# A change to a kernel

A Trainium2 kernel in raw Bass. Each change is traced through the code before it is run; then its result is given, and at the end why.

## The inputs

From the reference program:

~~~python
kernel_name = 'mk_conv_attn_hybrid_d2_conv_nchw256_r4_436eb7'
~~~

The reference program's inputs, by name, type and shape:

~~~text
x: float32 [16, 64, 16, 16]
L0_conv_W1: float32 [64, 64]
L0_conv_b1: float32 [64]
L0_conv_Wl: float32 [9, 256, 128]
L0_conv_bl: float32 [9, 128]
L0_conv_Wr: float32 [9, 256, 128]
L0_conv_Wf: float32 [128, 256]
L0_conv_bf: float32 [256]
L0_conv_W2: float32 [64, 64]
L0_conv_b2: float32 [64]
L1_attn_W_in: float32 [64, 256]
L1_attn_b_in: float32 [256]
L1_attn_W_conv: float32 [128, 128]
L1_attn_b_conv: float32 [128]
L1_attn_A_log: float32 [128, 16]
L1_attn_W_bc: float32 [128, 32]
L1_attn_b_bc: float32 [32]
L1_attn_W_dt: float32 [128, 128]
L1_attn_b_dt: float32 [128]
L1_attn_W_out: float32 [128, 64]
L1_attn_b_out: float32 [64]
L1_ffn_Wr: float32 [64, 8]
L1_ffn_br: float32 [8]
L1_ffn_ln_g: float32 [8, 64]
L1_ffn_ln_b: float32 [8, 64]
L1_ffn_W1: float32 [8, 64, 256]
L1_ffn_b1: float32 [8, 256]
L1_ffn_W2: float32 [8, 256, 64]
L1_ffn_b2: float32 [8, 64]
~~~

## The kernel

This version passes the check below. Parts that the changes do not touch are left out, as marked.

~~~python
import concourse.bass as bass
from concourse import mybir
from contextlib import ExitStack
B, D, HW = 16, 64, 256
HALF = B // 2
G = HALF
T = 2 * HW
HID, NODES, NE = 128, 64, 9
NODE = {"A": (0, 32), "B": (32, 48), "C": (48, 64)}
EDGES = [("A", "B"), ("B", "A"), ("A", "C"), ("C", "A"), ("B", "C"), ("C", "B"), ("A", "A"), ("B", "B"), ("C", "C")]
INNER, ST = 128, 16
BLK = INNER // ST
NBLK = INNER // BLK
SLOTS = NBLK // 2
CHUNKS = 4
EXP, FH = 8, 256
KC = FH // 128
NROWS = EXP * KC + NE + 2 + 1 + 1 + 1 + EXP + 1 + EXP + EXP
EPS = 1e-5
R, _at = {}, 0
for _name, _n in (("b1", EXP * KC), ("bl", NE), ("b_in", 2), ("b_conv", 1), ("b_dt", 1),
                  ("b_out", 1), ("b2", EXP), ("cb2", 1), ("ln_g", EXP), ("ln_b", EXP)):
    R[_name] = _at
    _at += _n
assert _at == NROWS
SEMS = """ld_x0 ld_x1 ld_rows ld_wgn ld_wr ld_wl ld_wf ld_wssm ld_ffn ld_dup
gn_stat gn_agg gn_avg gn_dev gn_dsq gn_var gn_ln gn_rs gn_out
k_zero k_ident k_sel k_misc k_selu k_selw k_mask k_cw1 bbx bbcol
ht_mm ht_ev mu_ready wrs_ready o_mm c_mm bls_ready c_ev r_add r_ready out_mm out_ev y_mm res_ready
prep1 cols_ev wmt_ev a_exp a_neg a_selx prep2 wz_hi wz_lo bz b1c wbr ffn_g ffn_h ffn_l
cen1 sq1 var1 ln1 rs1 xn1 xh1 xl1 z_mm g_mm xc sg
dtz_mm b_mm c_rep_mm sp_abs sp_exp sp_ln sp_relu cs dt u dt_out u_out dt_in0 dt_in1 dt_in2 dt_in3 u_in0 u_in1 u_in2 u_in3 col0 aexp
bm scan cm ysum
yg po t1 cen2 sq2 var2 ln2 rs2 r2 vq lnq rq tn xn2 xh2 xl2
lg lgb m1 dd ex s1 ms1 o1 e2 m2 s2 s2r ms2 o2 den rden num wt vhi vlo wtr wtc wb_mm wb
f1 gl f2 me acc out_sem""".split()
def rep(ap, axis, n):
    v = ap.unsqueeze(axis)
    return v.broadcast_to([*v.shape[:axis], n, *v.shape[axis + 1:]])
def build(nc, x, cW1, cb1, Wl, bl, Wr, Wf, bf, cW2, cb2, W_in, b_in, W_conv, b_conv, A_log, W_bc, b_bc,
          W_dt, b_dt, W_out, b_out, fWr, fbr, ln_g, ln_b, W1, b1, W2, b2, out):
    fp32, f32r = mybir.dt.float32, mybir.dt.float32r
    ALU = mybir.AluOpType
    ACT = mybir.ActivationFunctionType
    AX = mybir.AxisListType.X
    dt_dram = nc.dram_tensor("dt_scratch", (2, BLK, NBLK, T), fp32, kind="Internal").ap()
    u_dram = nc.dram_tensor("u_scratch", (2, BLK, NBLK, T), fp32, kind="Internal").ap()
    ctx = ExitStack()
    with ctx:
        def sb(name, shape, dt=fp32):
            return ctx.enter_context(nc.sbuf_tensor(name, shape, dt))
        S = {n: ctx.enter_context(nc.semaphore(n)) for n in SEMS}
        def since(eng, name, count):
            if count <= 0:
                return
            eng.wait_ge(S[name], count)
        def so_far(g, ahead):
            return min(g + ahead, G)
        res = sb("res", [128, HALF * HW])
# ... lines 60 to 67 left out
        blsum = sb("blsum", [128, 3])
        cT = sb("cT", [128, 3, B])
        ident = sb("ident", [128, 128])
        cen_m = sb("cen_m", [128, 128])
        avg_m = sb("avg_m", [128, 128])
        pair_m = sb("pair_m", [128, 128])
        gsel = sb("gsel", [128, NBLK])
        mask8 = sb("mask8", [128, BLK])
        selS = sb("selS", [128, 4, 32])
        selW = sb("selW", [32, EXP, 128], f32r)
        rank = sb("rank", [128, 4, EXP])
        epst = sb("epst", [128, 1])
        onet = sb("onet", [128, 1])
        cols = sb("cols", [128, NROWS])
        bbc = sb("bbc", [2, ST])
        bbx = sb("bbx", [2, ST, BLK])
        bbcol = sb("bbcol", [128, 2])
        Wins = sb("Wins", [128, 2 * INNER])
        WmT2 = sb("WmT2", [128, 2, 64])
        WzH = sb("WzH", [128, 128], f32r)
        WzL = sb("WzL", [128, 128], f32r)
        WgH = sb("WgH", [128, 128], f32r)
        WgL = sb("WgL", [128, 128], f32r)
        bz = sb("bz", [128, 1])
        Als = sb("Als", [128, ST])
# ... lines 93 to 111 left out
        rl = sb("rl", [128, T])
        u = rl
        dts = sb("dts", [128, 2, T])
        Cs = sb("Cs", [128, 2, T])
        av = sb("av", [128, NBLK, T])
        ub = sb("ub", [128, NBLK, T])
        RING = 6
        hs = sb("hs", [128, RING, 2, T])
        ygs = sb("ygs", [128, T])
        t1 = sb("t1s", [128, 2, HW])
        sq2 = sb("sq2s", [128, HW])
        rs2 = sb("rs2s", [128, HW])
        r2s = sb("r2s", [128, HW])
        vqs = sb("vqs", [128, HW])
        rqs = sb("rqs", [128, HW])
        tns = sb("tns", [128, HW])
        xnt2 = sb("xnt2", [64, T])
        X2 = sb("X2", [128, T], f32r)
        rt = sb("rt", [128, 12, 4, EXP])
        rv = sb("rv", [128, 8, 4])
        vv = sb("vv", [128, 2, 2, 2, EXP])
        wT = sb("wT", [32, HW], f32r)
        wbs = sb("wbs", [128, EXP, HW])
        hb = sb("hb", [128, 4, T])
        mes = sb("mes", [128, 4, HW])
        acc = sb("accs", [128, 2, HW])
        def within(buf, at, shape):
            n = 1
            for d in shape:
                n *= d
            names = "abcd"[:len(shape)]
            view = buf[:, at:at + n]
            if len(shape) > 1:
                view = view.rearrange("p (" + " ".join(names) + ") -> p " + " ".join(names), **dict(zip(names[1:], shape[1:])))
            return view, at + n
# ... lines 147 to 165 left out
        P = ctx.enter_context(nc.psum_tensor("P", [128, 8, 512], fp32))
        BB = 2
        XD, XA, XB, XC, YS = 3, 4, 5, 6, 7
        v = nc.vector
        a_ = nc.scalar
        pe = nc.tensor
        gp = nc.gpsimd
        def node_edges(t):
            return [i for i, (_, d) in enumerate(EDGES) if d == t]
# ... lines 175 to 194 left out
        def sp_out(sp_, g, p):
            sp_.wait_ge(S["acc"], EXP * (g + 1))
            for h in range(2):
                sp_.dma_start(ov[h, :, g:g + 1, :], acc[64 * h:64 * h + 64, p:p + 1, :]).then_inc(S["out_sem"], 16)
# ... lines 199 to 214 left out
            def row(name, ap, off=0):
                sp_.dma_start(rows[R[name] + off:R[name] + off + ap.shape[0], 0:ap.shape[-1]], ap).then_inc(S["ld_rows"], 16)
# ... lines 217 to 245 left out
        def step_input(eng, by, g, p):
            eng.wait_ge(S["sp_ln"], g + 1)
            eng.wait_ge(S["sp_relu"], g + 1)
            since(eng, "dt_out", 16 * (g - 1))
            by.tensor_tensor(dts[:, p, :], rl[:, :], sp[:, :], ALU.add).then_inc(S["dt"], 1)
            eng.wait_ge(S["dt"], g + 1)
            by.tensor_tensor(u[:, :], dts[:, p, :], xc[:, p, :], ALU.mult).then_inc(S["u"], 1)
        def pool_restart(eng, g, c):
            eng.wait_ge(S[f"dt_in{c}"], 16 * (g + 1))
            gp.memset(av[:, 4 * c:4 * c + 4, :].rearrange("p m (h f) -> p m h f", h=2)[:, :, :, 0:1], 0.0).then_inc(S["col0"], 1)
        def pool_slot(eng, g, p, n):
            eng.wait_ge(S["scan"], SLOTS * g + n + 1)
            if n == 0:
                eng.wait_ge(S["cs"], g + 1)
            at = (SLOTS * g + n) % RING
            gp.tensor_tensor(hs[:, at, :, :], hs[:, at, :, :],
                             rep(Cs[:, p, :], 1, 2), ALU.mult).then_inc(S["cm"], 1)
        def pool_acc(eng, g, p, e):
            eng.wait_ge(S["me"], EXP * g + e + 1)
            if e == 0:
                since(eng, "out_sem", 32 * g)
                prev = t1[:, p, :]
            else:
                eng.wait_ge(S["acc"], EXP * g + e)
                prev = acc[:, p, :]
            gp.tensor_tensor(acc[:, p, :], prev, mes[:, e % 4, :], ALU.add).then_inc(S["acc"], 1)
        @block.gpsimd
        def _(eng):
            gp.memset(cW1bd[:, :], 0.0).then_inc(S["k_cw1"], 1)
            gp.memset(ident[:, :], 0.0).then_inc(S["k_zero"], 1)
            gp.memset(avg_m[:, :], 0.0).then_inc(S["k_zero"], 1)
            gp.memset(cW2bd[:, :], 0.0).then_inc(S["k_zero"], 1)
            gp.memset(Wrt[:, :, :], 0.0).then_inc(S["k_zero"], 1)
            gp.memset(pair_m[:, :], 0.5).then_inc(S["k_zero"], 1)
            gp.memset(gsel[:, :], 1.0).then_inc(S["k_zero"], 1)
            gp.memset(selWf[:, :, :, :], 0.0).then_inc(S["k_zero"], 1)
            gp.memset(selS[:, :, :], 0.0).then_inc(S["k_zero"], 1)
            eng.wait_ge(S["k_zero"], 8)
            for h in range(2):
                gp.memset(avg_m[64 * h:64 * h + 64, 64 * h:64 * h + 64], 1.0 / D).then_inc(S["k_misc"], 1)
            eng.wait_ge(S["k_misc"], 2)
            gp.affine_select(out=ident[:, :], in_=ident[:, :], compare_op=ALU.not_equal, fill=1.0, base=0,
                             pattern=[[-1, 128]], channel_multiplier=1).then_inc(S["k_ident"], 1)
            pv = pair_m[:, :].rearrange("p (a b) -> p a b", b=2)
            gp.affine_select(out=pv, in_=pv, compare_op=ALU.is_ge, fill=0.0, base=0,
                             pattern=[[-2, 64], [0, 2]], channel_multiplier=1).then_inc(S["k_sel"], 1)
            gp.affine_select(out=gsel[:, :], in_=gsel[:, :], compare_op=ALU.is_ge, fill=0.0, base=0,
                             pattern=[[-BLK, NBLK]], channel_multiplier=1).then_inc(S["k_sel"], 1)
            gp.affine_select(out=selWf[:, :, :, :], in_=selWf[:, :, :, :], compare_op=ALU.not_equal, fill=1.0, base=0,
                             pattern=[[-1, EXP], [-2 * EXP, 2], [0, 64]], channel_multiplier=1).then_inc(S["k_sel"], 1)
            eng.wait_ge(S["k_sel"], 3)
            gp.affine_select(out=pv, in_=pv, compare_op=ALU.is_ge, fill=0.0, base=1,
                             pattern=[[2, 64], [0, 2]], channel_multiplier=-1).then_inc(S["k_sel"], 1)
            gp.affine_select(out=gsel[:, :], in_=gsel[:, :], compare_op=ALU.is_ge, fill=0.0, base=BLK - 1,
                             pattern=[[BLK, NBLK]], channel_multiplier=-1).then_inc(S["k_sel"], 1)
            gp.affine_select(out=selWf[:, :, :, :], in_=selWf[:, :, :, :], compare_op=ALU.not_equal, fill=1.0, base=-EXP,
                             pattern=[[-1, EXP], [-2 * EXP, 2], [0, 64]], channel_multiplier=1).then_inc(S["k_sel"], 1)
            gp.memset(epst[:, :], EPS).then_inc(S["k_misc"], 1)
            gp.memset(onet[:, :], 1.0).then_inc(S["k_misc"], 1)
            for e in range(EXP):
                gp.memset(rank[:, :, e:e + 1], float(EXP - e)).then_inc(S["k_misc"], 1)
            eng.wait_ge(S["k_ident"], 1)
            gp.tensor_tensor(cen_m[:, :], ident[:, :], avg_m[:, :], ALU.subtract).then_inc(S["k_misc"], 1)
            eng.wait_ge(S["ld_wr"], 32)
            for ti, t in enumerate("ABC"):
                e0, e1, e2 = node_edges(t)
                gp.tensor_tensor(Wrsum[:, ti], Wrs_raw[:, e0], Wrs_raw[:, e1], ALU.add).then_inc(S["wrs_ready"], 1)
            eng.wait_ge(S["wrs_ready"], 3)
            for ti, t in enumerate("ABC"):
                gp.tensor_tensor(Wrsum[:, ti], Wrsum[:, ti], Wrs_raw[:, node_edges(t)[2]], ALU.add).then_inc(S["wrs_ready"], 1)
            eng.wait_ge(S["ld_ffn"], 32)
            eng.wait_ge(S["cols_ev"], 1)
            gp.tensor_tensor(W1g[:, :, :], W1r[:, :, :], rep(cols[:, R["ln_g"]:R["ln_g"] + EXP], 2, FH),
                             ALU.mult).then_inc(S["ffn_g"], 1)
            eng.wait_ge(S["ffn_h"], 1)
            gp.tensor_tensor(W1L[:, :, :], W1g[:, :, :], W1H[:, :, :], ALU.subtract).then_inc(S["ffn_l"], 1)
            for c in range(2):
                pool_restart(eng, 0, c)
            def body(i, p, nxt, nxt2, prev):
                q = 1 - p
                def weighted(lo):
                    if prev is not None:
                        for e in range(lo, lo + 2):
                            pool_acc(eng, prev, q, e)
                pool_slot(eng, i, p, 0)
                if nxt is not None:
                    step_input(eng, gp, nxt, q)
                pool_restart(eng, i, 2)
                pool_slot(eng, i, p, 1)
                pool_slot(eng, i, p, 2)
                pool_restart(eng, i, 3)
                pool_slot(eng, i, p, 3)
                weighted(0)
                pool_slot(eng, i, p, 4)
                weighted(2)
                pool_slot(eng, i, p, 5)
                weighted(4)
                pool_slot(eng, i, p, 6)
                pool_slot(eng, i, p, 7)
                if nxt is not None:
                    pool_restart(eng, nxt, 0)
                    pool_restart(eng, nxt, 1)
                weighted(6)
# ... lines 349 to 352 left out
        def act_lnA1(eng, g, bank=XD):
            eng.wait_ge(S["cen1"], g + 1)
            since(eng, "var1", g)
            a_.activation(sq[:, :], P[:, bank, 0:HW], ACT.Square).then_inc(S["sq1"], 1)
        def act_lnA2(eng, g, bank=XD):
            eng.wait_ge(S["var1"], g + 1)
            since(eng, "xn1", 2 * g)
            a_.activation(rs[:, :], P[:, bank, HW:T], ACT.Ln, bias=epst[:, 0:1]).then_inc(S["ln1"], 1)
            eng.wait_ge(S["ln1"], g + 1)
            a_.activation(rs[:, :], rs[:, :], ACT.Exp, scale=-0.5).then_inc(S["rs1"], 1)
        def act_siluz(eng, g):
            eng.wait_ge(S["z_mm"], g + 1)
            since(eng, "c_rep_mm", g - 1)
            since(eng, "b_mm", g - 1)
            since(eng, "u", g - 1)
            a_.activation(xc[:, g % 2, :], P[:, XA, :], ACT.Silu, bias=bz[:, 0:1]).then_inc(S["xc"], 1)
        def act_silug(eng, g):
            eng.wait_ge(S["g_mm"], g + 1)
            since(eng, "yg", g - 2)
            a_.activation(sg[:, g % 3, :], P[:, XC, :], ACT.Silu, bias=cols[:, R["b_in"] + 1:R["b_in"] + 2]).then_inc(S["sg"], 1)
        def act_abs(eng, g):
            eng.wait_ge(S["dtz_mm"], g + 1)
            since(eng, "dt", g)
            a_.activation(sp[:, :], P[:, XA, :], ACT.Abs, bias=cols[:, R["b_dt"]:R["b_dt"] + 1]).then_inc(S["sp_abs"], 1)
        def act_softplus(eng, g):
            eng.wait_ge(S["sp_abs"], g + 1)
            a_.activation(sp[:, :], sp[:, :], ACT.Exp, scale=-1.0).then_inc(S["sp_exp"], 1)
            eng.wait_ge(S["sp_exp"], g + 1)
            a_.activation(sp[:, :], sp[:, :], ACT.Ln, bias=onet[:, 0:1]).then_inc(S["sp_ln"], 1)
        def act_c(eng, g, p):
            eng.wait_ge(S["c_rep_mm"], g + 1)
            since(eng, "cm", SLOTS * (g - 1))
            a_.activation(Cs[:, p, :], P[:, XC, :], ACT.Identity, bias=bbcol[:, 1:2]).then_inc(S["cs"], 1)
        def act_decay(eng, g, lo, hi):
            for m in range(lo, hi):
                if m % 4 == 0:
                    eng.wait_ge(S[f"dt_in{m // 4}"], 16 * (g + 1))
                steps = av[:, m, :].rearrange("p (h f) -> p h f", h=2)[:, :, 1:HW]
                a_.activation(steps, steps, ACT.Exp, scale=Aneg[:, m:m + 1]).then_inc(S["aexp"], 1)
        def act_lnF1(eng, g):
            eng.wait_ge(S["cen2"], g + 1)
            since(eng, "var2", g)
            a_.activation(sq2[:, :], P[:, XB, 0:HW], ACT.Square).then_inc(S["sq2"], 1)
        def act_lnF2(eng, g):
            eng.wait_ge(S["var2"], g + 1)
            since(eng, "tn", g)
            since(eng, "r2", g)
            a_.activation(rs2[:, :], P[:, XB, HW:T], ACT.Ln, bias=epst[:, 0:1]).then_inc(S["ln2"], 1)
            eng.wait_ge(S["ln2"], g + 1)
            a_.activation(rs2[:, :], rs2[:, :], ACT.Exp, scale=-0.5).then_inc(S["rs2"], 1)
            eng.wait_ge(S["rs2"], g + 1)
            since(eng, "vq", g)
            a_.activation(r2s[:, :], rs2[:, :], ACT.Square).then_inc(S["r2"], 1)
        def act_lnF3(eng, g):
            eng.wait_ge(S["vq"], g + 1)
            since(eng, "xn2", 2 * g)
            a_.activation(rqs[:, :], vqs[:, :], ACT.Ln, bias=epst[:, 0:1]).then_inc(S["lnq"], 1)
            eng.wait_ge(S["lnq"], g + 1)
            a_.activation(rqs[:, :], rqs[:, :], ACT.Exp, scale=-0.5).then_inc(S["rq"], 1)
        def act_router(eng, g):
            eng.wait_ge(S["dd"], g + 1)
            a_.activation(rt[:, 2], rt[:, 1], ACT.Exp).then_inc(S["ex"], 1)
        def act_wt(eng, g):
            eng.wait_ge(S["wtr"], 2 * (g + 1))
            since(eng, "wb_mm", EXP * g)
            a_.activation(wT[:, :], P[0:32, XD, 0:HW], ACT.Copy).then_inc(S["wtc"], 1)
        def act_wb(eng, g, r):
            eng.wait_ge(S["wb_mm"], EXP * g + 2 * r + 2)
            if r == 0:
                since(eng, "me", EXP * g)
            a_.activation(wbs[:, 2 * r:2 * r + 2, :].rearrange("p e f -> p (e f)"), P[:, YS, :], ACT.Copy).then_inc(S["wb"], 1)
        def act_gelu(eng, g, p):
            for r in (2 * p, 2 * p + 1):
                eng.wait_ge(S["f1"], EXP * KC * g + r + 1)
                since(eng, "f2", EXP * KC * g + max(r - 3, 0))
                a_.activation(hb[:, r % 4, :], P[:, (XA, XB)[r % 2], :], ACT.Gelu, bias=b1c[:, r:r + 1]).then_inc(S["gl"], 1)
        @block.scalar
        def _(eng):
            for ap, src, sem in ((Wcv[:, :], W_conv, "ld_wssm"), (Als[:, :], A_log, "ld_wssm"), (Wins[0:64, :], W_in, "ld_wssm"),
                                 (Wins[64:128, :], W_in, "ld_wssm"), (Wbcs[:, :], W_bc, "ld_wssm"), (Wdts[:, :], W_dt, "ld_wssm"),
                                 *((Wouts[32 * q:32 * q + 32, :], W_out.rearrange("(c q e) n -> q c e n", c=4, q=4)[q], "ld_wssm") for q in range(4))):
                eng.dma_start(ap, src).then_inc(S[sem], 16)
            a_.preload_act_table_set("natural_log_exp_and_others")
            eng.wait_ge(S["k_misc"], 3)
            eng.wait_ge(S["gn_var"], 1)
            a_.activation(gvar[:, :], P[:, 0, 2 * HALF:3 * HALF], ACT.Ln, bias=epst[:, 0:1]).then_inc(S["gn_ln"], 1)
            eng.wait_ge(S["gn_ln"], 1)
            a_.activation(grs[:, :], gvar[:, :], ACT.Exp, scale=-0.5).then_inc(S["gn_rs"], 1)
            eng.wait_ge(S["prep1"], 4)
            eng.wait_ge(S["wmt_ev"], 2)
            a_.activation(Aexp[:, :], P[:, 7, 192:192 + NBLK], ACT.Exp).then_inc(S["a_exp"], 1)
            eng.wait_ge(S["ffn_g"], 1)
            a_.activation(W1H[:, :, :], W1g[:, :, :], ACT.Copy).then_inc(S["ffn_h"], 1)
            eng.wait_ge(S["r_add"], 3)
            for b in (0, HALF // 2):
                part = rT[:, :, :].rearrange("p (h b) n -> p h b n", h=2)[:, :, b:b + HALF // 2, :]
                a_.activation(part, part, ACT.Relu, scale=1.0 / 3.0).then_inc(S["r_ready"], 1)
            def body(i, p, nxt, nxt2, prev):
                q = 1 - p
                if nxt2 is not None:
                    act_lnA1(eng, nxt2)
                act_decay(eng, i, 4, 5)
                if nxt2 is not None:
                    act_lnA2(eng, nxt2)
                act_decay(eng, i, 5, 6)
                if prev is not None:
                    act_lnF1(eng, prev)
                act_decay(eng, i, 6, 7)
                if prev is not None:
                    act_lnF2(eng, prev)
                if nxt is not None:
                    act_c(eng, nxt, q)
                if prev is not None:
                    act_lnF3(eng, prev)
                    act_router(eng, prev)
                act_decay(eng, i, 7, 11)
                if prev is not None:
                    act_wt(eng, prev)
                act_decay(eng, i, 11, NBLK)
                if prev is not None:
                    a_.preload_act_table_set("gelu_and_others")
                    for n in range(EXP):
                        act_gelu(eng, prev, n)
                        if n < EXP // 2:
                            act_wb(eng, prev, n)
                if nxt2 is not None:
                    a_.preload_act_table_set("silu_and_others")
                    act_siluz(eng, nxt2)
                    act_silug(eng, nxt2)
                a_.preload_act_table_set("natural_log_exp_and_others")
                if nxt is not None:
                    act_decay(eng, nxt, 0, 2)
                if nxt2 is not None:
                    act_abs(eng, nxt2)
                    act_softplus(eng, nxt2)
                if nxt is not None:
                    act_decay(eng, nxt, 2, 4)
# ... lines 490 to 499 left out
            act_lnA2(eng, 1)
            a_.preload_act_table_set("silu_and_others")
            act_siluz(eng, 1)
            act_silug(eng, 1)
            a_.preload_act_table_set("natural_log_exp_and_others")
            act_abs(eng, 1)
            act_softplus(eng, 1)
            act_decay(eng, 0, 0, 4)
            for i in range(G):
                body(i, i % 2, i + 1 if i + 1 < G else None, i + 2 if i + 2 < G else None, i - 1 if i > 0 else None)
            act_lnF1(eng, G - 1)
            act_lnF2(eng, G - 1)
            act_lnF3(eng, G - 1)
            act_router(eng, G - 1)
            a_.preload_act_table_set("gelu_and_others")
            for n in range(EXP):
                act_gelu(eng, G - 1, n)
                if n == 0:
                    act_wt(eng, G - 1)
                if n < EXP // 2:
                    act_wb(eng, G - 1, n)
        ring = P[:, 0:2, :]
        def dve_slot(eng, g, n):
            c = n // 2
            if n == 0:
                eng.wait_ge(S["b_mm"], g + 1)
            if n % 2 == 0:
                eng.wait_ge(S[f"u_in{c}"], 16 * (g + 1))
            since(eng, "scan", SLOTS * g + n)
            v.scalar_tensor_tensor(out=ring, in0=rep(P[:, BB, :], 1, 2), scalar=bbcol[:, 0:1], in1=ub[:, 2 * n:2 * n + 2, :],
                                   op0=ALU.add, op1=ALU.mult).then_inc(S["bm"], 1)
            eng.wait_ge(S["bm"], SLOTS * g + n + 1)
            eng.wait_ge(S["aexp"], NBLK * g + 2 * n + 2)
            if n % 2 == 0:
                eng.wait_ge(S["col0"], CHUNKS * g + c + 1)
            since(eng, "ysum", 4 * g + n // 2 + 1 - RING // 2)
            v.tensor_tensor_scan(hs[:, (SLOTS * g + n) % RING].rearrange("p a t -> p (a t)"), av[:, 2 * n:2 * n + 2, :].rearrange("p a t -> p (a t)"),
                                 ring.rearrange("p a t -> p (a t)"), 0.0, ALU.mult, ALU.add).then_inc(S["scan"], 1)
        def dve_xn(eng, g, bank=XD):
            eng.wait_ge(S["rs1"], g + 1)
            since(eng, "xl1", g)
            for h in range(2):
                q = slice(64 * h, 64 * h + 64)
                v.tensor_tensor(xnt[:, HW * h:HW * h + HW], P[q, bank, 0:HW], rs[q, :], ALU.mult).then_inc(S["xn1"], 1)
        def dve_xsplit(eng, g):
            eng.wait_ge(S["xn1"], 2 * (g + 1))
            since(eng, "g_mm", g)
            v.tensor_copy(Xs[0:64, :], xnt[:, :]).then_inc(S["xh1"], 1)
            eng.wait_ge(S["xh1"], g + 1)
            v.tensor_tensor(Xs[64:128, :], xnt[:, :], Xs[0:64, :], ALU.subtract).then_inc(S["xl1"], 1)
        def dve_relu(eng, g):
            bdt = cols[:, R["b_dt"]:R["b_dt"] + 1]
            eng.wait_ge(S["sp_abs"], g + 1)
            since(eng, "u_out", 16 * g)
            v.tensor_scalar(rl[:, :], P[:, XA, :], bdt, 0.0, ALU.add, ALU.max).then_inc(S["sp_relu"], 1)
        def dve_gate(eng, g):
            eng.wait_ge(S["ysum"], 4 * (g + 1))
            eng.wait_ge(S["sg"], g + 1)
            since(eng, "po", g)
            v.tensor_tensor(ygs[:, :], P[:, YS, :], sg[:, g % 3, :], ALU.mult).then_inc(S["yg"], 1)
        def dve_t1(eng, g, p):
            eng.wait_ge(S["po"], g + 1)
            v.scalar_tensor_tensor(out=t1[:, p, :], in0=P[:, XC, 0:HW], scalar=cols[:, R["b_out"]:R["b_out"] + 1],
                                   in1=res[:, slice(g * HW, g * HW + HW)], op0=ALU.add, op1=ALU.add).then_inc(S["t1"], 1)
        def dve_lnF(eng, g):
            eng.wait_ge(S["rs2"], g + 1)
            since(eng, "lg", g)
            since(eng, "xn2", 2 * g)
            v.tensor_tensor(tns[:, :], P[:, XB, 0:HW], rs2[:, :], ALU.mult).then_inc(S["tn"], 1)
            eng.wait_ge(S["r2"], g + 1)
            since(eng, "lnq", g)
            v.tensor_tensor(vqs[:, :], P[:, XB, HW:T], r2s[:, :], ALU.mult).then_inc(S["vq"], 1)
        def dve_xn2(eng, g):
            eng.wait_ge(S["rq"], g + 1)
            eng.wait_ge(S["tn"], g + 1)
            since(eng, "xl2", g)
            for h in range(2):
                q = slice(64 * h, 64 * h + 64)
                v.tensor_tensor(xnt2[:, HW * h:HW * h + HW], tns[q, :], rqs[q, :], ALU.mult).then_inc(S["xn2"], 1)
            eng.wait_ge(S["xn2"], 2 * (g + 1))
            since(eng, "f1", EXP * KC * g)
            v.tensor_copy(X2[0:64, :], xnt2[:, :]).then_inc(S["xh2"], 1)
            eng.wait_ge(S["xh2"], g + 1)
            v.tensor_tensor(X2[64:128, :], xnt2[:, :], X2[0:64, :], ALU.subtract).then_inc(S["xl2"], 1)
        def dve_router1(eng, g):
            eng.wait_ge(S["lg"], 2 * (g + 1))
            since(eng, "dd", g)
            v.tensor_tensor(rt[:, 0], P[:, XB, 0:4 * EXP].rearrange("p (c e) -> p c e", e=EXP),
                            rep(brs[:, :], 1, 4), ALU.add).then_inc(S["lgb"], 1)
            eng.wait_ge(S["lgb"], g + 1)
            v.tensor_reduce(rv[:, 0], rt[:, 0], AX, ALU.max).then_inc(S["m1"], 1)
            eng.wait_ge(S["m1"], g + 1)
            since(eng, "ex", g)
            v.tensor_tensor(rt[:, 1], rt[:, 0], rep(rv[:, 0], 2, EXP), ALU.subtract).then_inc(S["dd"], 1)
        def dve_router2(eng, g):
            bc = lambda k: rep(rv[:, k], 2, EXP)
            eng.wait_ge(S["ex"], g + 1)
            v.scalar_tensor_tensor(out=rt[:, 3], in0=rt[:, 2], scalar=1.0, in1=rank[:, :, :], op0=ALU.is_ge, op1=ALU.mult).then_inc(S["s1"], 1)
            eng.wait_ge(S["s1"], g + 1)
            v.tensor_reduce(rv[:, 1], rt[:, 3], AX, ALU.max).then_inc(S["ms1"], 1)
            eng.wait_ge(S["ms1"], g + 1)
            v.tensor_tensor(rt[:, 4], rt[:, 3], bc(1), ALU.is_equal).then_inc(S["o1"], 1)
            eng.wait_ge(S["o1"], g + 1)
            v.scalar_tensor_tensor(out=rt[:, 5], in0=rt[:, 4], scalar=-2.0, in1=rt[:, 2], op0=ALU.mult, op1=ALU.add).then_inc(S["e2"], 1)
            eng.wait_ge(S["e2"], g + 1)
            v.tensor_reduce(rv[:, 2], rt[:, 5], AX, ALU.max).then_inc(S["m2"], 1)
            eng.wait_ge(S["m2"], g + 1)
            v.tensor_tensor(rt[:, 6], rt[:, 5], bc(2), ALU.is_equal).then_inc(S["s2"], 1)
            v.tensor_scalar(rv[:, 4], rv[:, 2], 1.0, None, ALU.add).then_inc(S["den"], 1)
            eng.wait_ge(S["s2"], g + 1)
            v.tensor_tensor(rt[:, 7], rt[:, 6], rank[:, :, :], ALU.mult).then_inc(S["s2r"], 1)
            eng.wait_ge(S["den"], g + 1)
            v.reciprocal(rv[:, 5], rv[:, 4]).then_inc(S["rden"], 1)
            eng.wait_ge(S["s2r"], g + 1)
            v.tensor_reduce(rv[:, 3], rt[:, 7], AX, ALU.max).then_inc(S["ms2"], 1)
            eng.wait_ge(S["ms2"], g + 1)
            v.tensor_tensor(rt[:, 8], rt[:, 7], bc(3), ALU.is_equal).then_inc(S["o2"], 1)
            eng.wait_ge(S["o2"], g + 1)
            v.tensor_tensor(rt[:, 9], rt[:, 8], bc(2), ALU.mult).then_inc(S["num"], 1)
            eng.wait_ge(S["num"], g + 1)
            v.tensor_tensor(rt[:, 10], rt[:, 9], rt[:, 4], ALU.add).then_inc(S["wt"], 1)
            eng.wait_ge(S["wt"], g + 1)
            eng.wait_ge(S["rden"], g + 1)
            v.tensor_tensor(rt[:, 11], rt[:, 10], bc(5), ALU.mult).then_inc(S["vhi"], 1)
            eng.wait_ge(S["vhi"], 2 * g + 1)
            w4 = rt[:, 11].rearrange("p (q h) e -> p q h e", h=2)
            since(eng, "wtr", 2 * g)
            v.tensor_copy(vv[:, :, :, 0, :].bitcast(f32r), w4).then_inc(S["vhi"], 1)
            eng.wait_ge(S["vhi"], 2 * g + 2)
            v.tensor_tensor(vv[:, :, :, 1, :], w4, vv[:, :, :, 0, :], ALU.subtract).then_inc(S["vlo"], 1)
        def dve_expert(eng, g, e):
            if e % 2 == 0:
                eng.wait_ge(S["f2"], EXP * KC * g + 2 * KC * (e // 2 + 1))
                eng.wait_ge(S["wb"], EXP // 2 * g + e // 2 + 1)
            since(eng, "acc", EXP * g + max(e - 3, 0))
            v.scalar_tensor_tensor(out=mes[:, e % 4, :], in0=P[:, (XC, XD)[e // 2 % 2], HW * (e % 2):HW * (e % 2) + HW],
                                   scalar=cols[:, R["b2"] + e:R["b2"] + e + 1], in1=wbs[:, e, :],
                                   op0=ALU.add, op1=ALU.mult).then_inc(S["me"], 1)
        @block.vector
        def _(eng):
# ... lines 640 to 652 left out
            eng.wait_ge(S["gn_dev"], 2)
            v.tensor_tensor(gdev[:, 0, :], gdev[:, 0, :], gdev[:, 0, :], ALU.mult).then_inc(S["gn_dsq"], 1)
            eng.wait_ge(S["gn_dsq"], 1)
            v.tensor_tensor(gdev[:, 1, :], gdev[:, 0, :], mv[:, :, 1], ALU.add).then_inc(S["gn_dsq"], 1)
            eng.wait_ge(S["gn_rs"], 1)
            for b in range(HALF):
                v.tensor_scalar(gn[:, b, :], rv3[:, b, :], gmean[:, b:b + 1], grs[:, b:b + 1], ALU.subtract, ALU.mult).then_inc(S["gn_out"], 1)
            eng.wait_ge(S["k_ident"], 1)
            v.tensor_reduce(mask8[:, :], ident[:, :].rearrange("p (j e) -> p e j", e=BLK), AX, ALU.add).then_inc(S["k_mask"], 1)
            eng.wait_ge(S["ld_wssm"], 160)
            eng.wait_ge(S["k_mask"], 1)
            v.tensor_tensor(Asel[:, :, :], rep(Als[:, :], 2, BLK), rep(mask8[:, :], 1, ST), ALU.mult).then_inc(S["a_selx"], 1)
            def features(fh):
                for c in range(2):
                    eng.wait_ge(S["ht_mm"], 2 * fh + c + 1)
                    v.tensor_tensor(hT[:, fh].rearrange("p (h b) n -> p b h n", h=2)[:, 4 * c:4 * c + 4],
                                    P[:, 2 * fh + c, :].rearrange("p (b h n) -> p b h n", h=2, n=NODES),
                                    rep(rep(cb1s[:, :], 1, 2), 1, 4), ALU.add).then_inc(S["ht_ev"], 1)
# ... lines 671 to 681 left out
            for ti, t in enumerate("ABC"):
                lo, hi = NODE[t]
                v.tensor_scalar(mu[:, ti], mu[:, ti], 1.0 / (hi - lo), None, ALU.mult).then_inc(S["mu_ready"], 1)
            eng.wait_ge(S["prep1"], 4)
            v.tensor_copy(bbcol[:, :], P[:, 7, 208:210]).then_inc(S["bbcol"], 1)
# ... lines 687 to 707 left out
            eng.wait_ge(S["a_exp"], 1)
            v.tensor_scalar(Aneg[:, :], Aexp[:, :], -1.0, None, ALU.mult).then_inc(S["a_neg"], 1)
            for i in range(2):
                v.tensor_copy(Wrep[:, i], rep(Wbcs[:, ST * i:ST * i + ST], 2, BLK)).then_inc(S["wbr"], 1)
# ... lines 712 to 729 left out
            def outputs(c):
                eng.wait_ge(S["out_mm"], c + 1)
                v.tensor_tensor(gn[:, 2 * c:2 * c + 2, :], P[:, c, :].rearrange("p (b f) -> p b f", f=HW),
                                rep(bfs[:, :], 1, 2), ALU.add).then_inc(S["out_ev"], 1)
            def residual(c):
                eng.wait_ge(S["y_mm"], c + 1)
                v.scalar_tensor_tensor(out=res[:, 512 * c:512 * c + 512], in0=P[:, 4 + c, :], scalar=cols[:, R["cb2"]:R["cb2"] + 1],
                                       in1=res[:, 512 * c:512 * c + 512], op0=ALU.add, op1=ALU.add).then_inc(S["res_ready"], 1)
# ... lines 738 to 745 left out
            def body(i, p, nxt, nxt2, prev):
                q = 1 - p
                def experts(lo):
                    if prev is not None:
                        dve_expert(eng, prev, lo)
                        dve_expert(eng, prev, lo + 1)
                dve_slot(eng, i, 0)
                if prev is not None:
                    dve_gate(eng, prev)
                if nxt is not None:
                    dve_relu(eng, nxt)
                if prev is not None:
                    dve_t1(eng, prev, q)
                dve_slot(eng, i, 1)
                if prev is not None:
                    dve_lnF(eng, prev)
                if nxt2 is not None:
                    dve_xn(eng, nxt2)
                if prev is not None:
                    dve_router1(eng, prev)
                    dve_router2(eng, prev)
                    dve_xn2(eng, prev)
                if nxt2 is not None:
                    dve_xsplit(eng, nxt2)
                dve_slot(eng, i, 2)
                dve_slot(eng, i, 3)
                experts(0)
                dve_slot(eng, i, 4)
                experts(2)
                dve_slot(eng, i, 5)
                experts(4)
                dve_slot(eng, i, 6)
                dve_slot(eng, i, 7)
                experts(6)
            dve_xn(eng, 0, XA)
            dve_xsplit(eng, 0)
            dve_relu(eng, 0)
            step_input(eng, v, 0, 0)
            dve_xn(eng, 1)
            dve_xsplit(eng, 1)
            eng.wait_ge(S["prep2"], 3)
            v.tensor_tensor(b1c[:, :], P[:, XB, 0:EXP * KC], cols[:, R["b1"]:R["b1"] + EXP * KC], ALU.add).then_inc(S["b1c"], 1)
            for i in range(G):
                body(i, i % 2, i + 1 if i + 1 < G else None, i + 2 if i + 2 < G else None, i - 1 if i > 0 else None)
            dve_gate(eng, G - 1)
            dve_t1(eng, G - 1, 1)
            dve_lnF(eng, G - 1)
            dve_router1(eng, G - 1)
            dve_xn2(eng, G - 1)
            dve_router2(eng, G - 1)
            for e in range(EXP):
                dve_expert(eng, G - 1, e)
        def pe_sum(eng, g, k):
            eng.wait_ge(S["cm"], SLOTS * g + 2 * k + 2)
            if k == 0:
                since(eng, "yg", g)
                since(eng, "wb", EXP // 2 * min(g, G - 1))
            for q in range(4):
                n = 2 * k + q // 2
                last = pe.matmul(P[32 * q:32 * q + 32, YS, :], selS[:, k, :], hs[:, (SLOTS * g + n) % RING, q % 2, :],
                                 start=(k == 0), stop=(k == 3))
            last.then_inc(S["ysum"], 1)
        def pe_cenA(eng, g, bank=XD):
            since(eng, "me", EXP * (g - 3))
            pe.matmul(P[:, bank, 0:HW], cen_m[:, :], res[:, slice(g * HW, g * HW + HW)], start=True, stop=True).then_inc(S["cen1"], 1)
        def pe_varA(eng, g, bank=XD):
            eng.wait_ge(S["sq1"], g + 1)
            pe.matmul(P[:, bank, HW:T], avg_m[:, :], sq[:, :], start=True, stop=True).then_inc(S["var1"], 1)
        def pe_projz(eng, g):
            eng.wait_ge(S["xl1"], g + 1)
            since(eng, "sp_relu", g)
            since(eng, "gl", EXP * KC * (g - 2) - 1)
            pe.matmul(P[:, XA, :], WzH[:, :], Xs[:, :], start=True, stop=False)
            pe.matmul(P[:, XA, :], WzL[:, :], Xs[:, :], start=False, stop=True).then_inc(S["z_mm"], 1)
        def pe_projg(eng, g):
            since(eng, "cs", g)
            since(eng, "me", EXP * (g - 2) - 2)
            pe.matmul(P[:, XC, :], WgH[:, :], Xs[:, :], start=True, stop=False)
            pe.matmul(P[:, XC, :], WgL[:, :], Xs[:, :], start=False, stop=True).then_inc(S["g_mm"], 1)
        def pe_dtz(eng, g):
            eng.wait_ge(S["xc"], g + 1)
            pe.matmul(P[:, XA, :], Wdts[:, :], xc[:, g % 2, :], start=True, stop=True).then_inc(S["dtz_mm"], 1)
        def pe_b(eng, g):
            eng.wait_ge(S["xc"], g + 1)
            since(eng, "bm", SLOTS * g)
            pe.matmul(P[:, BB, :], Wrep[:, 0].rearrange("p s e -> p (s e)"), xc[:, g % 2, :], start=True, stop=True).then_inc(S["b_mm"], 1)
        def pe_c(eng, g):
            eng.wait_ge(S["sg"], g + 1)
            since(eng, "t1", g - 1)
            pe.matmul(P[:, XC, :], Wrep[:, 1].rearrange("p s e -> p (s e)"), xc[:, g % 2, :], start=True, stop=True).then_inc(S["c_rep_mm"], 1)
        def pe_po(eng, g):
            eng.wait_ge(S["yg"], g + 1)
            since(eng, "me", EXP * g)
            eng.wait_ge(S["sg"], so_far(g, 3))
            for h in range(2):
                last = pe.matmul(P[64 * h:64 * h + 64, XC, 0:HW], Wouts[:, :], ygs[:, HW * h:HW * h + HW], start=True, stop=True)
            last.then_inc(S["po"], 1)
        def pe_cenF(eng, g, p):
            eng.wait_ge(S["t1"], g + 1)
            since(eng, "gl", EXP * KC * g)
            pe.matmul(P[:, XB, 0:HW], cen_m[:, :], t1[:, p, :], start=True, stop=True).then_inc(S["cen2"], 1)
        def pe_varF(eng, g):
            eng.wait_ge(S["sq2"], g + 1)
            pe.matmul(P[:, XB, HW:T], avg_m[:, :], sq2[:, :], start=True, stop=True).then_inc(S["var2"], 1)
        def pe_router(eng, g):
            eng.wait_ge(S["tn"], g + 1)
            eng.wait_ge(S["vq"], g + 1)
            for q in range(2):
                pe.matmul(P[:, XB, 2 * EXP * q:2 * EXP * q + 2 * EXP], tns[:, 128 * q:128 * q + 128],
                          Wrt[:, :, :].rearrange("p h e -> p (h e)"), start=True, stop=True).then_inc(S["lg"], 1)
        def pe_wt(eng, g):
            eng.wait_ge(S["vlo"], g + 1)
            eng.wait_ge(S["xn1"], 2 * so_far(g, 4))
            since(eng, "me", EXP * g)
            for q in range(2):
                pe.transpose(P[0:32, XD, 128 * q:128 * q + 128], vv[:, q].rearrange("p h r e -> p (h r e)"), ident[:, :]).then_inc(S["wtr"], 1)
        def pe_wb(eng, g, r):
            if r == 0:
                eng.wait_ge(S["wtc"], g + 1)
            else:
                eng.wait_ge(S["wb"], EXP // 2 * g + r)
            for e in (2 * r, 2 * r + 1):
                pe.matmul(P[:, YS, HW * (e % 2):HW * (e % 2) + HW], selW[:, e, :], wT[:, :],
                          start=True, stop=True).then_inc(S["wb_mm"], 1)
        def pe_f1(eng, g, r):
            e, k = r // KC, r % KC
            if r == 0:
                eng.wait_ge(S["xl2"], g + 1)
                eng.wait_ge(S["sp_relu"], so_far(g, 2))
            if r == 1:
                eng.wait_ge(S["lgb"], g + 1)
            if r >= 2:
                eng.wait_ge(S["gl"], EXP * KC * g + r - 1)
            bank = (XA, XB)[r % 2]
            pe.matmul(P[:, bank, :], W1H[:, e, 128 * k:128 * k + 128], X2[:, :], start=True, stop=False)
            pe.matmul(P[:, bank, :], W1L[:, e, 128 * k:128 * k + 128], X2[:, :], start=False, stop=True).then_inc(S["f1"], 1)
        def pe_f2(eng, g, r):
            e, k = r // KC, r % KC
            eng.wait_ge(S["gl"], EXP * KC * g + r + 1)
            pair = r // (2 * KC)
            if r == 0:
                eng.wait_ge(S["cs"], so_far(g, 2))
            if r == 2 * KC:
                eng.wait_ge(S["wtc"], g + 1)
# ... lines 890 to 895 left out
        def pe_pair(eng, g, p):
            if p < EXP:
                pe_f1(eng, g, 2 * p)
                pe_f1(eng, g, 2 * p + 1)
            if p > 0:
                pe_f2(eng, g, 2 * p - 2)
                pe_f2(eng, g, 2 * p - 1)
        def pe_warm(eng, n, bank=YS):
            for _ in range(n):
                pe.matmul(P[:, bank, :], WzH[:, :], W1H[:, 0:2, :].rearrange("p e f -> p (e f)"), start=True, stop=True)
        @block.tensor
        def _(eng):
# ... lines 908 to 914 left out
            def features(fh):
                for b in range(HALF):
                    if fh == 0:
                        eng.wait_ge(S["gn_out"], b + 1)
                    last = pe.matmul(P[:, 2 * fh + b // 4, 128 * (b % 4):128 * (b % 4) + 128], gn[:, b, 128 * fh:128 * fh + 128],
                                     cW1bd[:, :], start=True, stop=True)
                    if b % 4 == 3:
                        last.then_inc(S["ht_mm"], 1)
# ... lines 923 to 955 left out
            def outputs(c):
                eng.wait_ge(S["r_ready"], c // 2 + 1)
                for b in range(2 * c, 2 * c + 2):
                    for h in range(2):
                        last = pe.matmul(P[64 * h:64 * h + 64, c, HW * (b % 2):HW * (b % 2) + HW], rT[:, HALF * h + b, :], Wfs[:, :],
                                         start=True, stop=True)
                last.then_inc(S["out_mm"], 1)
            def mixed(c):
                eng.wait_ge(S["out_ev"], c + 1)
                pe.matmul(P[:, 4 + c, :], cW2bd[:, :], gn[:, 2 * c:2 * c + 2, :].rearrange("p b f -> p (b f)"), start=True, stop=True).then_inc(S["y_mm"], 1)
            outputs(0)
            outputs(1)
            eng.wait_ge(S["c_ev"], 3)
            eng.wait_ge(S["r_add"], 3)
            eng.wait_ge(S["wz_lo"], 2)
            eng.wait_ge(S["bz"], 1)
            mixed(0)
            outputs(2)
            mixed(1)
            outputs(3)
            eng.wait_ge(S["k_misc"], 13)
            eng.wait_ge(S["res_ready"], 1)
            pe_cenA(eng, 0, XA)
            mixed(2)
            mixed(3)
            pe_varA(eng, 0, XA)
            pe_projz(eng, 0)
            eng.wait_ge(S["res_ready"], 4)
            pe_projg(eng, 0)
            pe_cenA(eng, 1)
            pe_dtz(eng, 0)
            eng.wait_ge(S["wbr"], 2)
            pe_b(eng, 0)
# ... lines 989 to 991 left out
            for e in range(EXP):
                for k in range(KC):
                    last = pe.matmul(P[:, XB, KC * e + k:KC * e + k + 1], W1r[0:64, e, 128 * k:128 * k + 128],
                                     cols[0:64, R["ln_b"] + e:R["ln_b"] + e + 1], start=True, stop=True)
            last.then_inc(S["prep2"], 1)
# ... lines 997 to 1001 left out
            def body(i, p, nxt, nxt2, prev):
                q = 1 - p
                if nxt2 is not None:
                    pe_varA(eng, nxt2)
                if prev is not None:
                    pe_po(eng, prev)
                    pe_warm(eng, 2)
                    pe_cenF(eng, prev, q)
                if nxt is not None:
                    pe_c(eng, nxt)
                if prev is not None:
                    pe_warm(eng, 2)
                    pe_varF(eng, prev)
                    pe_warm(eng, 6)
                    pe_router(eng, prev)
                    pe_warm(eng, 12)
                    pe_wt(eng, prev)
                    pe_warm(eng, 6)
                    pe_pair(eng, prev, 0)
                    pe_warm(eng, 8)
                    pe_wb(eng, prev, 0)
                    for n in range(1, 4):
                        pe_pair(eng, prev, n)
                        pe_wb(eng, prev, n)
                    pe_pair(eng, prev, 4)
                pe_sum(eng, i, 0)
                pe_sum(eng, i, 1)
                if prev is not None:
                    for n in range(5, 8):
                        pe_pair(eng, prev, n)
                pe_sum(eng, i, 2)
                if nxt2 is not None:
                    pe_projz(eng, nxt2)
                    pe_projg(eng, nxt2)
                if prev is not None:
                    pe_pair(eng, prev, 8)
                if nxt2 is not None:
                    pe_dtz(eng, nxt2)
                if nxt is not None:
                    pe_b(eng, nxt)
                if i + 3 < G:
                    pe_cenA(eng, i + 3)
                if prev is not None:
                    pe_warm(eng, 8, XB)
                pe_sum(eng, i, 3)
# ... lines 1047 to 1071 left out
_INS = [('x', 'x'), ('L0_conv_W1', 'cW1'), ('L0_conv_b1', 'cb1'), ('L0_conv_Wl', 'Wl'), ('L0_conv_bl', 'bl'),
# ... lines 1073 to 1078 left out
def kernel(**inputs):
# ... lines 1080 to 1085 left out
    for name, short in _INS:
        a = _np.ascontiguousarray(inputs[name])
        arrays[f"in_{name}"] = a
        args[short] = nc.dram_tensor(f"in_{name}", a.shape, _mybir.dt.from_np(a.dtype), kind="ExternalInput").ap()
    args["out"] = nc.dram_tensor("out_0", (B, D, 16, 16), _mybir.dt.float32, kind="ExternalOutput").ap()
# ... lines 1091 to 1094 left out
~~~

## The check

Each version is built for the chip and then run in the instruction-level simulator with its race detector on. The run must end, and the outputs must be finite and agree with the reference within bounds. A version can fail by a data race, a semaphore race, a deadlock, NaN or inf, wrong values, a read of memory that it has not written, or a refusal by the build. The simulator fills memory that was never written with NaN and refuses most reads of bytes that still belong to an earlier tile.

## Change 1, to the kernel above

~~~diff
--- before.py
+++ after.py
@@ -31,7 +31,7 @@
 cen1 sq1 var1 ln1 rs1 xn1 xh1 xl1 z_mm g_mm xc sg
 dtz_mm b_mm c_rep_mm sp_abs sp_exp sp_ln sp_relu cs dt u dt_out u_out dt_in0 dt_in1 dt_in2 dt_in3 u_in0 u_in1 u_in2 u_in3 col0 aexp
 bm scan cm ysum
-yg po t1 cen2 sq2 var2 ln2 rs2 r2 vq lnq rq tn xn2 xh2 xl2
+yg po t1 cen2 sq2 var2 ln2 rs2 lnq rq tn xn2 xh2 xl2
 lg lgb m1 dd ex s1 ms1 o1 e2 m2 s2 s2r ms2 o2 den rden num wt vhi vlo wtr wtc wb_mm wb
 f1 gl f2 me acc out_sem""".split()
 def rep(ap, axis, n):
@@ -77,6 +77,7 @@
         selW = sb("selW", [32, EXP, 128], f32r)
         rank = sb("rank", [128, 4, EXP])
         epst = sb("epst", [128, 1])
+        eps2t = sb("eps2t", [128, 1])
         onet = sb("onet", [128, 1])
         cols = sb("cols", [128, NROWS])
         bbc = sb("bbc", [2, ST])
@@ -121,8 +122,6 @@
         t1 = sb("t1s", [128, 2, HW])
         sq2 = sb("sq2s", [128, HW])
         rs2 = sb("rs2s", [128, HW])
-        r2s = sb("r2s", [128, HW])
-        vqs = sb("vqs", [128, HW])
         rqs = sb("rqs", [128, HW])
         tns = sb("tns", [128, HW])
         xnt2 = sb("xnt2", [64, T])
@@ -301,6 +300,7 @@
             gp.affine_select(out=selWf[:, :, :, :], in_=selWf[:, :, :, :], compare_op=ALU.not_equal, fill=1.0, base=-EXP,
                              pattern=[[-1, EXP], [-2 * EXP, 2], [0, 64]], channel_multiplier=1).then_inc(S["k_sel"], 1)
             gp.memset(epst[:, :], EPS).then_inc(S["k_misc"], 1)
+            gp.memset(eps2t[:, :], EPS * EPS).then_inc(S["k_misc"], 1)
             gp.memset(onet[:, :], 1.0).then_inc(S["k_misc"], 1)
             for e in range(EXP):
                 gp.memset(rank[:, :, e:e + 1], float(EXP - e)).then_inc(S["k_misc"], 1)
@@ -396,17 +396,11 @@
         def act_lnF2(eng, g):
             eng.wait_ge(S["var2"], g + 1)
             since(eng, "tn", g)
-            since(eng, "r2", g)
             a_.activation(rs2[:, :], P[:, XB, HW:T], ACT.Ln, bias=epst[:, 0:1]).then_inc(S["ln2"], 1)
+            since(eng, "xn2", 2 * g)
+            a_.activation(rqs[:, :], P[:, XB, HW:T], ACT.Ln, scale=1.0 + EPS, bias=eps2t[:, 0:1]).then_inc(S["lnq"], 1)
             eng.wait_ge(S["ln2"], g + 1)
             a_.activation(rs2[:, :], rs2[:, :], ACT.Exp, scale=-0.5).then_inc(S["rs2"], 1)
-            eng.wait_ge(S["rs2"], g + 1)
-            since(eng, "vq", g)
-            a_.activation(r2s[:, :], rs2[:, :], ACT.Square).then_inc(S["r2"], 1)
-        def act_lnF3(eng, g):
-            eng.wait_ge(S["vq"], g + 1)
-            since(eng, "xn2", 2 * g)
-            a_.activation(rqs[:, :], vqs[:, :], ACT.Ln, bias=epst[:, 0:1]).then_inc(S["lnq"], 1)
             eng.wait_ge(S["lnq"], g + 1)
             a_.activation(rqs[:, :], rqs[:, :], ACT.Exp, scale=-0.5).then_inc(S["rq"], 1)
         def act_router(eng, g):
@@ -433,7 +427,7 @@
                                  *((Wouts[32 * q:32 * q + 32, :], W_out.rearrange("(c q e) n -> q c e n", c=4, q=4)[q], "ld_wssm") for q in range(4))):
                 eng.dma_start(ap, src).then_inc(S[sem], 16)
             a_.preload_act_table_set("natural_log_exp_and_others")
-            eng.wait_ge(S["k_misc"], 3)
+            eng.wait_ge(S["k_misc"], 4)
             eng.wait_ge(S["gn_var"], 1)
             a_.activation(gvar[:, :], P[:, 0, 2 * HALF:3 * HALF], ACT.Ln, bias=epst[:, 0:1]).then_inc(S["gn_ln"], 1)
             eng.wait_ge(S["gn_ln"], 1)
@@ -463,7 +457,6 @@
                 if nxt is not None:
                     act_c(eng, nxt, q)
                 if prev is not None:
-                    act_lnF3(eng, prev)
                     act_router(eng, prev)
                 act_decay(eng, i, 7, 11)
                 if prev is not None:
@@ -509,7 +502,6 @@
                 body(i, i % 2, i + 1 if i + 1 < G else None, i + 2 if i + 2 < G else None, i - 1 if i > 0 else None)
             act_lnF1(eng, G - 1)
             act_lnF2(eng, G - 1)
-            act_lnF3(eng, G - 1)
             act_router(eng, G - 1)
             a_.preload_act_table_set("gelu_and_others")
             for n in range(EXP):
@@ -563,19 +555,14 @@
                                    in1=res[:, slice(g * HW, g * HW + HW)], op0=ALU.add, op1=ALU.add).then_inc(S["t1"], 1)
         def dve_lnF(eng, g):
             eng.wait_ge(S["rs2"], g + 1)
-            since(eng, "lg", g)
-            since(eng, "xn2", 2 * g)
+            since(eng, "lg", 2 * g)
             v.tensor_tensor(tns[:, :], P[:, XB, 0:HW], rs2[:, :], ALU.mult).then_inc(S["tn"], 1)
-            eng.wait_ge(S["r2"], g + 1)
-            since(eng, "lnq", g)
-            v.tensor_tensor(vqs[:, :], P[:, XB, HW:T], r2s[:, :], ALU.mult).then_inc(S["vq"], 1)
         def dve_xn2(eng, g):
             eng.wait_ge(S["rq"], g + 1)
-            eng.wait_ge(S["tn"], g + 1)
             since(eng, "xl2", g)
             for h in range(2):
                 q = slice(64 * h, 64 * h + 64)
-                v.tensor_tensor(xnt2[:, HW * h:HW * h + HW], tns[q, :], rqs[q, :], ALU.mult).then_inc(S["xn2"], 1)
+                v.tensor_tensor(xnt2[:, HW * h:HW * h + HW], P[q, XB, 0:HW], rqs[q, :], ALU.mult).then_inc(S["xn2"], 1)
             eng.wait_ge(S["xn2"], 2 * (g + 1))
             since(eng, "f1", EXP * KC * g)
             v.tensor_copy(X2[0:64, :], xnt2[:, :]).then_inc(S["xh2"], 1)
@@ -584,7 +571,7 @@
         def dve_router1(eng, g):
             eng.wait_ge(S["lg"], 2 * (g + 1))
             since(eng, "dd", g)
-            v.tensor_tensor(rt[:, 0], P[:, XB, 0:4 * EXP].rearrange("p (c e) -> p c e", e=EXP),
+            v.tensor_tensor(rt[:, 0], P[:, XA, 0:4 * EXP].rearrange("p (c e) -> p c e", e=EXP),
                             rep(brs[:, :], 1, 4), ALU.add).then_inc(S["lgb"], 1)
             eng.wait_ge(S["lgb"], g + 1)
             v.tensor_reduce(rv[:, 0], rt[:, 0], AX, ALU.max).then_inc(S["m1"], 1)
@@ -762,9 +749,9 @@
                 if nxt2 is not None:
                     dve_xn(eng, nxt2)
                 if prev is not None:
+                    dve_xn2(eng, prev)
                     dve_router1(eng, prev)
                     dve_router2(eng, prev)
-                    dve_xn2(eng, prev)
                 if nxt2 is not None:
                     dve_xsplit(eng, nxt2)
                 dve_slot(eng, i, 2)
@@ -790,8 +777,8 @@
             dve_gate(eng, G - 1)
             dve_t1(eng, G - 1, 1)
             dve_lnF(eng, G - 1)
+            dve_xn2(eng, G - 1)
             dve_router1(eng, G - 1)
-            dve_xn2(eng, G - 1)
             dve_router2(eng, G - 1)
             for e in range(EXP):
                 dve_expert(eng, G - 1, e)
@@ -849,9 +836,9 @@
             pe.matmul(P[:, XB, HW:T], avg_m[:, :], sq2[:, :], start=True, stop=True).then_inc(S["var2"], 1)
         def pe_router(eng, g):
             eng.wait_ge(S["tn"], g + 1)
-            eng.wait_ge(S["vq"], g + 1)
+            eng.wait_ge(S["sp_relu"], so_far(g, 2))
             for q in range(2):
-                pe.matmul(P[:, XB, 2 * EXP * q:2 * EXP * q + 2 * EXP], tns[:, 128 * q:128 * q + 128],
+                pe.matmul(P[:, XA, 2 * EXP * q:2 * EXP * q + 2 * EXP], tns[:, 128 * q:128 * q + 128],
                           Wrt[:, :, :].rearrange("p h e -> p (h e)"), start=True, stop=True).then_inc(S["lg"], 1)
         def pe_wt(eng, g):
             eng.wait_ge(S["vlo"], g + 1)
@@ -871,8 +858,6 @@
             e, k = r // KC, r % KC
             if r == 0:
                 eng.wait_ge(S["xl2"], g + 1)
-                eng.wait_ge(S["sp_relu"], so_far(g, 2))
-            if r == 1:
                 eng.wait_ge(S["lgb"], g + 1)
             if r >= 2:
                 eng.wait_ge(S["gl"], EXP * KC * g + r - 1)
@@ -973,7 +958,7 @@
             outputs(2)
             mixed(1)
             outputs(3)
-            eng.wait_ge(S["k_misc"], 13)
+            eng.wait_ge(S["k_misc"], 14)
             eng.wait_ge(S["res_ready"], 1)
             pe_cenA(eng, 0, XA)
             mixed(2)
~~~

### Trace

1. The hunks in order.
- SEMS drops `r2` and `vq`.
- `eps2t` [128,1] is added; `r2s` and `vqs` (1 KiB per partition each) go.
- Pool adds `gp.memset(eps2t[:, :], EPS * EPS)` with a `k_misc` increment, between `epst` and `onet`.
- `act_lnF2` drops the r2 work and takes a second Ln from bank XB into `rqs`, then Exp; `act_lnF3` and its calls go.
- The ACT wait on `k_misc` becomes 4.
- `dve_lnF` waits `lg` 2g and drops `vqs`.
- `dve_xn2` reads `P[q, XB, 0:HW]` and drops its `tn` wait.
- `dve_router1` reads XA.
- `dve_xn2` moves ahead of the router, in body and tail.
- `pe_router` writes XA, drops `vq`, gains `sp_relu`.
- `pe_f1` r=0 loses `sp_relu` and gains `lgb`, which r=1 loses.
- The PE wait on `k_misc` becomes 14.

2. `k_misc` count. Increments: avg_m 2, epst 1, eps2t 1, onet 1, rank 8, cen_m 1, so 14. PE's 14 is the whole total. ACT's 4 covers 2 + epst + eps2t. Can onet's increment stand in for eps2t's? All come from Pool, each core takes instructions in order, and an instruction completes when all eight cores have finished, so the fourth is eps2t. `onet` is first read in `act_softplus`, behind `sp_abs`, which is behind `dtz_mm`, issued after PE's wait for 14. Any `k_misc` wait in the left-out lines is not visible.

3. Is the new formula equal? Before: rs2 = (v+e)^-0.5, vq = v/(v+e), rq = (vq+e)^-0.5. The product is (v + e(v+e))^-0.5 = (v(1+e) + e²)^-0.5. The new Ln has `scale=1.0 + EPS` and bias e² = 1e-10, then Exp with scale -0.5, which gives that product directly. `dve_xn2` multiplies the centred values in XB 0:HW, not `tns`. The values match up to rounding.

4. Operand legality. The new Ln reads PSUM fp32, writes SBUF fp32, and has a [128,1] bias. `dve_xn2` has one PSUM and one SBUF input, both starting at partition 64h, output at partition 0: the shape of `dve_xn`. The router matmul outputs are 16 columns each at XA 0 and 16, inside one bank. Each has `start=True` and stands alone, so clearing the first's bits loses no data.

5. ACT buffers at g=0, 3, 7. `rs2` is overwritten after `tn` ≥ 0, 3, 7: its only reader is now the tns multiply of g-1. `rqs` is overwritten after `xn2` ≥ 0, 6, 14, both reads of g-1. Each Exp waits for its own Ln (`ln2`, `lnq` ≥ g+1). The removed `r2` and `vq` waits guarded accesses that are gone.

6. `tns` reuse. Readers are now only the two router matmuls. `since(eng, "lg", 2 * g)` gives 0, 6, 14 at those g, exactly both matmuls of each earlier step. The old `xn2` guard is no longer needed because `dve_xn2` does not read `tns`.

7. Bank XB: who may overlap? `cen2`, `sq2`, `var2` form a chain, so `var2` ≥ g+1 covers 0:HW too. ACT's two Lns both precede the rs2 Exp in ACT's strict FIFO. DVE's tns read waits for `rs2`, so neither Ln runs beside it. `dve_xn2` waits for `rq`, after both. Does the next XB writer come too early? f1 r=1 follows r=0 in PE order, and r=0 waits for `xl2` ≥ g+1. `xl2` follows `xh2`, which follows `wait_ge(S["xn2"], 2 * (g + 1))`. So every read of XB is over. The missing `tn` wait before `dve_xn2` exposes nothing.

8. Bank XA before the router. In body i, g = i-1. PE's last XA write was `pe_dtz(i+1)` in body i-1, read by `act_abs(i+1)` and `dve_relu(i+1)`. The new wait is `sp_relu` ≥ min(g+2, 8). For i=3, g=2 that is 4, meaning relu(3); but the live content is dtz(4), whose relu gives 5. Is relu(4) therefore unguarded?

9. The count alone is one short, so another line must close it. `pe_router` also waits `tn` ≥ 3. DVE body 3 issues relu(4), t1(2), slot 1, then tns(2). The tns multiply waits `rs2`, which depends through `var2`, `sq2`, `cen2` on `t1` ≥ 3, and t1 was issued after relu(4) on the strict FIFO. The Trainium skill's VectorE page has a warning about stale reads of a write. Here the hazard is relu's PSUM read against a later PE write, so that warning does not bite. relu itself waited for `sp_abs` ≥ 5, so ACT's read is over. Closed by `tn`.

10. Older XA readers: gelu r=14 of g-1. `pe_pair(…, 8)` in the earlier body runs f2 r=15 after `gl` ≥ 16(g-1)+16, so it is done. At i=1 no gelu exists. At i=7, relu(7) ran in body 6, and step 8's wait is 8, which is met. In the tail g=7 the wait is min(9, 8) = 8, which can be met. The tail's PE lines are left out.

11. XA after the router. `dve_router1` waits `lg` ≥ 2(g+1) and reads XA 0:32. f1 r=0, the next XA writer, now waits `lgb` ≥ g+1. The warm matmuls between target YS. No PE write meets that read. The dropped `sp_relu` at r=0 is repeated upstream in the same queue by `pe_router`, and XB at r=1 inherits the `lgb` wait.

12. Deadlock in body i. PE: varF, router (`tn`), wt (`vlo`), f1 (`xl2`, `lgb`). DVE: tns (`rs2`), xn(nxt2), xn2 (`rq`, `xl2` ≥ g, `f1` ≥ 16g), router1 (`lg`), router2 (`ex`). ACT: F1, F2 giving rs2 and rq with no DVE result of this g, then act_c, then router (`dd`). For g=3, `f1` ≥ 48 was issued by PE in the previous body. `rs1` for xn(nxt2) comes from act_lnA2, before F1. `act_c` waits `c_rep_mm`, issued by PE before varF. No cycle. Moving xn2 ahead removes its dependence on the router and puts the router behind xn2's waits.

13. Names. `r2s`, `vqs`, `S["r2"]`, `S["vq"]` and `act_lnF3` have no printed use left. `eps2t` is written by Pool and first read in body 1, after ACT's wait for 4. Space falls.

14. Forecast. No fault follows from the printed lines. The riskiest new access is the router's write into XA while relu(g+2) might still read it, since the added `sp_relu` count is one short. `eng.wait_ge(S["tn"], g + 1)` closes it through DVE order and the t1 chain. The rest of the risk lies in the unprinted tail and setup waits. The version is expected to pass.

Verdict before the run: it passes the check (chance of passing: 88 in 100).

### Result

The version passed the check. It also gave the right result on a Trainium2 chip.

## Why change 1 passed

A near version failed with a data race:

~~~text
PsumBankConflict: PSUM bank conflict (core 0): PE WRITE(P) and the earlier DVE READ(P) both use PSUM bank 5, partitions 0-31, and nothing orders them: the earlier instruction is DVE instruction #125 and engine PE is only synchronized with DVE instructions through #122.
Prior Instruction I-1990 : DVE TensorTensor wait:S[rq]>=1 out=[dt.float32@xnt2_set:[[512, 64], [1, 256]]] in=[dt.float32@P_set+2560:[[4096, 64], [1, 256]], dt.float32@rqs_set:[[256, 64], [1, 256]]] op=AluOpType.mult  update:S[xn2]++1
[cut]
~~~

From that version to this one:

~~~diff
--- before.py
+++ after.py
@@ -572,5 +572,5 @@
             eng.wait_ge(S["lg"], 2 * (g + 1))
             since(eng, "dd", g)
-            v.tensor_tensor(rt[:, 0], P[:, XB, HW:HW + 4 * EXP].rearrange("p (c e) -> p c e", e=EXP),
+            v.tensor_tensor(rt[:, 0], P[:, XA, 0:4 * EXP].rearrange("p (c e) -> p c e", e=EXP),
                             rep(brs[:, :], 1, 4), ALU.add).then_inc(S["lgb"], 1)
             eng.wait_ge(S["lgb"], g + 1)
@@ -837,7 +837,7 @@
         def pe_router(eng, g):
             eng.wait_ge(S["tn"], g + 1)
-            eng.wait_ge(S["lnq"], g + 1)
+            eng.wait_ge(S["sp_relu"], so_far(g, 2))
             for q in range(2):
-                pe.matmul(P[:, XB, HW + 2 * EXP * q:HW + 2 * EXP * q + 2 * EXP], tns[:, 128 * q:128 * q + 128],
+                pe.matmul(P[:, XA, 2 * EXP * q:2 * EXP * q + 2 * EXP], tns[:, 128 * q:128 * q + 128],
                           Wrt[:, :, :].rearrange("p h e -> p (h e)"), start=True, stop=True).then_inc(S["lg"], 1)
         def pe_wt(eng, g):
@@ -859,6 +859,4 @@
             if r == 0:
                 eng.wait_ge(S["xl2"], g + 1)
-                eng.wait_ge(S["sp_relu"], so_far(g, 2))
-            if r == 1:
                 eng.wait_ge(S["lgb"], g + 1)
             if r >= 2:
~~~

The change makes `dve_xn2` read PSUM: `P[q, XB, 0:HW]` replaces `tns[q, :]`. Bank XB therefore stays in use by DVE after `tn`, until `xn2`. The easiest break was a router matmul writing that bank once `tn` was up.

The near version did that, with output at `P[:, XB, HW + 2 * EXP * q:...]` behind only `tn` and `lnq`. `tn` covers the tns multiply and `lnq` covers ACT's reads; neither covers `xn2`. The message shows the read of `P_set+2560` (5 × 512, so bank 5) with `wait:S[rq]>=1`, and PE synchronized only through DVE #122 against the read's #125. The PE writer is cut; it is likely the first router matmul. Disjoint columns do not help: the message and the Trainium skill's PSUM page both count a conflict by bank and 32-partition quadrant.

This version writes the router to `P[:, XA, ...]`. The next XB writer, f1 r=1, follows r=0, whose `eng.wait_ge(S["xl2"], g + 1)` comes after both `xn2` reads. In XA, `sp_relu` with `tn` covers the old relu read, and `lgb`, now at r=0, covers the logits read before f1 overwrites XA.

The trace in hindsight. The forecast was right. Step 7 decided it: `xl2` after `xn2` holds off the next XB write. Steps 8, 9 and 11 close XA. Recounted for i=3, g=2: the wait is min(4, 8) = 4, relu(4) gives 5, and `t1` ≥ 3 through `tn` closes the gap.

Step 12 is false where it says "with no DVE result of this g": `act_lnF1` waits `cen2`, and `pe_cenF` waits `t1` ≥ g+1, a DVE result of this g, as step 9 says itself. DVE issues t1 before it waits for `rs2`, so no cycle follows.

The pass settles, in the simulator, the doubts about the unprinted tail and setup waits named in steps 2, 10 and 14. The chip run shows only a right result.

To carry over. When a read moves from an SBUF copy back to its PSUM bank, check every later write to that bank and quadrant, other columns included, for a wait that covers the new last read, and check other engines' reads there for their order against the new read. When the writer moves to another bank, check that bank's earlier readers and next writer too.
